# A change to a kernel

A Trainium2 kernel in raw Bass. Each change is traced through the code before it is run; then its result is given, and at the end why.

## The inputs

From the reference program:

~~~python
kernel_name = 'mk_gnn_preln_d1_gnn_r8_6d69e6'
~~~

The reference program's inputs, by name, type and shape:

~~~text
x: float32 [6250, 64]
src: int32 [200000]
dst: int32 [200000]
edge_attr_8: float32 [200000, 8]
L0_gnn_pp_W1: float32 [64, 64]
L0_gnn_pp_b1: float32 [64]
L0_gnn_pp_W2: float32 [64, 64]
L0_gnn_pp_b2: float32 [64]
L0_gnn_pi_W1: float32 [128, 64]
L0_gnn_pi_b1: float32 [64]
L0_gnn_pi_W2: float32 [64, 64]
L0_gnn_pi_b2: float32 [64]
L0_gnn_pi_W3: float32 [64, 512]
L0_gnn_ii_W1: float32 [64, 64]
L0_gnn_ii_b1: float32 [64]
L0_gnn_ii_W2: float32 [64, 64]
L0_gnn_ii_b2: float32 [64]
~~~

## The kernel

This version passes the check below. Parts that the changes do not touch are left out, as marked.

~~~python
from contextlib import ExitStack
import numpy as np
import concourse.bass as bass
from concourse import mybir
def program(nc, x, src, dst, edge_attr, pp_W1, pp_b1, pp_W2, pp_b2, pi_W1, pi_b1, pi_W2, pi_b2, pi_W3,
            ii_W1, ii_b1, ii_W2, ii_b2, out, u_tab, v_tab, loc_tab):
    f32, i32, u32, bf16 = mybir.dt.float32, mybir.dt.int32, mybir.dt.uint32, mybir.dt.bfloat16
    ALU, ACT, AX = mybir.AluOpType, mybir.ActivationFunctionType, mybir.AxisListType
    N, D = x.shape
    E, NB = edge_attr.shape
    P = 128
    EPS = 1e-5
    NPP = 50
    NP = N // NPP
    PAIRS = NPP // 2
    CHUNKS = [(q, min(4, PAIRS - q)) for q in range(0, PAIRS, 4)]
    NC = len(CHUNKS)
    HALF = 24
    X_CUTS = [0, 8, 24, 50]
    ON_ACT = (5, 6)
    SHARES = (slice(0, 112), slice(112, NP))
    TILES = 4
    GE = P * TILES
    FULL = E // GE
    PART = (E - FULL * GE) // TILES
    NG = FULL + 1
    RB = 4
    RQ = -(-NG // RB)
    W = P // 3
    BW = 512
    NBLK = -(-N // BW)
    F = NB * D
    FC = F // P
    NBT = TILES * NB
    QT = P // TILES
    UR = 8
    VR = 4
    HR = 4
    BR = 8
    BT = 4
    PIECE = 16
    PIECES = -(-FULL // PIECE)
    LD = 8
    UN = UR
    LOOP_END = NG // UN * UN
    VPR = 4
    assert NP * NPP == N and PART * TILES + FULL * GE == E and F == FC * P and NG <= PIECE * PIECES
    assert 3 * NB <= QT == 32 and UN % BR == 0 and 2 * D == P and RQ <= P
    ctx = ExitStack()
    with ctx:
        def sb(name, shape, dt=f32):
            return ctx.enter_context(nc.sbuf_tensor(name, shape, dt))
        def sem(name):
            return ctx.enter_context(nc.semaphore(name))
        def sems(name, n):
            return [sem(f"{name}{i}") for i in range(n)]
        x_sb = sb("x_sb", [NP, NPP * D])
        basis = sb("basis", [P, NG * NBT])
        src_e = sb("src_e", [P, NG * TILES], i32)
        loc_e = sb("loc_e", [P, NG * TILES])
        dst_e = loc_e[:, :].bitcast(i32)
        base_row = sb("base_row", [1, NG], i32)
        acc_all = sb("acc_all", [P, NBLK * BW])
        acc = acc_all[0:D + 1, :]
        ident = sb("ident", [P, P])
        ident_b = sb("ident_b", [P, P], bf16)
# ... lines 67 to 71 left out
        g_sb = sb("g_sb", [P, FC, D])
        w_out = sb("w_out", [D + 1, D])
        z_bias = sb("z_bias", [P, 1])
        s_bias = sb("s_bias", [P, 1])
# ... lines 76 to 81 left out
        st_sb = sb("st_sb", [P, 2, GE])
        b_parts = sb("b_parts", [P, 2 * PIECE, TILES, QT], bf16)
        b_rest = sb("b_rest", [P, PIECE, TILES, NB])
        bt_sb = sb("bt_sb", [P, BR, P], bf16)
        o_sb = sb("o_sb", [P, 2, FC, GE])
# ... lines 87 to 101 left out
        wt = sb("wt", [D, 3, D])
        a12 = sb("a12", [D, 2, D])
        w3t = sb("w3t", [D, F])
        b2col = sb("b2col", [D, 1])
        pb1col = sb("pb1col", [D, 1])
        b2row = sb("b2row", [1, D])
        uvw = sb("uvw", [P, 2, P])
        stats = sb("stats", [NP, 7, NPP])
        rowst = sb("rowst", [RQ, 5, RB])
        span1 = sb("span1", [1, 1])
        ones1 = sb("ones1", [1, P])
        zero1 = sb("zero1", [P, 1])
        dst_raw = sb("dst_raw", [RQ, RB, GE], i32)
        loc_rows = sb("loc_rows", [RQ, RB, TILES, P], bf16)
        a_t = acc_all[:, 0:PAIRS * NP]
        v_parts = acc_all[0:NP, PAIRS * NP:PAIRS * NP + VPR * 12 * D].bitcast(bf16).rearrange(
            "p (r i w d) -> p r i w d", r=VPR, w=3, d=D)
        h_t = st_sb[:, :, 0:4 * NP]
        u_out = basis[0:NP, 8 * PIECE * NBT:8 * PIECE * NBT + NPP * D].rearrange("p (i d) -> p i d", d=D)
        v_rest = loc_bc[0:NP].rearrange("p r e -> p (r e)").bitcast(f32).rearrange("p (r i d) -> p r i d", r=2, d=D)
        node_area = o_sb[0:NP, :, :, :].rearrange("p a c e -> p (a c e)")
        xn = node_area[:, 0:NPP * D].rearrange("p (i d) -> p i d", d=D)
        bn = node_area[:, NPP * D:NPP * (D + 6)].rearrange("p (i s) -> p i s", s=6)
        spread_ps = ctx.enter_context(nc.psum_tensor("spread_ps", [P, TILES, FC * P], f32))
        bank = [spread_ps[:, i, :] for i in range(TILES)] + [
            ctx.enter_context(nc.psum_tensor(f"bank{i}", [P, 512], f32))[:, :] for i in range(TILES, 8)]
        s_ps = [bank[4][:, 0:2 * P], bank[5][:, 0:2 * P]]
        z_ps, t_ps = bank[6][:, 0:2 * P], bank[6][:, 2 * P:2 * P + TILES * D]
        seg_ps = bank[7][0:D + 1, 0:W]
        blk_ps = bank[7][0:D + 1, :]
        x_in = sems("x_in", len(X_CUTS) - 1)
        w1_in = sem("w1_in")
        w2_in = sem("w2_in")
        weights_in = sem("weights_in")
        padded = sem("padded")
        consts = sem("consts")
        rows_in = sem("rows_in")
        first = sem("first")
        var_made = sem("var_made")
# ... lines 141 to 191 left out
        seg_ready = sem("seg_ready")
        acc_done = sem("acc_done")
        g_idx = sem("g_idx")
        g_rows = sem("g_rows")
# ... lines 196 to 201 left out
        g_z = sem("g_z")
        g_tt = sem("g_tt")
        g_tps = sem("g_tps")
        g_t = sem("g_t")
        g_hot = sem("g_hot")
        g_seg = sem("g_seg")
        acc_ready = sem("acc_ready")
        y_ps = sem("y_ps")
        y_ready = sem("y_ready")
        stored = sem("stored")
        block = ctx.enter_context(nc.Block())
        def nodes_of(c):
            q0, n = CHUNKS[c]
            return slice(2 * q0, 2 * (q0 + n)), 2 * n
        def ld_count(k):
            return 32 * (k // LD + 1)
        V_STORES = [32 * len(range(i, NC, VPR)) for i in range(VPR)]
        N_WEIGHTS = 8
        STEPS = range(NG + 5)
        def has(g):
            return 0 <= g < NG
        @block.sync
        def _(sp):
            xv = x.rearrange("(p i) d -> p (i d)", i=NPP)
            for k, (lo, hi) in enumerate(zip(X_CUTS, X_CUTS[1:])):
                for some in SHARES:
                    sp.dma_start(x_sb[some, lo * D:hi * D], xv[some, lo * D:hi * D]).then_inc(x_in[k], 16)
            edges = edge_attr[0:FULL * GE, :].rearrange("(g p j) b -> p g (j b)", p=P, j=TILES)
            bv = basis[:, :].rearrange("p (g f) -> p g f", f=NBT)
            ids = lambda of: of[0:FULL * GE].rearrange("(g p j) -> p g j", p=P, j=TILES)
            src_to = src_e[:, :].rearrange("p (g j) -> p g j", j=TILES)
            dst_to = dst_e.rearrange("p (g j) -> p g j", j=TILES)
            rest = lambda of: of[FULL * GE:E].rearrange("(p j) -> p j", j=TILES)
            def cut_of(k):
                return slice(k * PIECE, min((k + 1) * PIECE, FULL))
            def load_src(k):
                sp.dma_start(src_to[:, cut_of(k), :], ids(src)[:, cut_of(k), :]).then_inc(ld[k % LD], 16)
            def load_basis(k):
                sp.dma_start(bv[:, cut_of(k), :], edges[:, cut_of(k), :]).then_inc(ld[k % LD], 16)
            def load_last():
                sp.dma_start(src_e[0:PART, FULL * TILES:], rest(src)).then_inc(last_in, 16)
                sp.dma_start(basis[0:PART, FULL * NBT:], edge_attr[FULL * GE:E, :].rearrange(
                    "(p j) b -> p (j b)", j=TILES)).then_inc(last_in, 16)
# ... lines 245 to 263 left out
            load_basis(1)
            u_v = u_tab.rearrange("(p i) d -> p i d", i=NPP)
            v_v = v_tab.rearrange("(p i) w d -> p i (w d)", i=NPP)
            for c in range(NC):
                i, n = nodes_of(c)
                sp.wait_ge(u_ready, c + 1)
                for some in SHARES:
                    sp.dma_start(u_v[some, i, :], u_out[some, i, :]).then_inc(u_stored, 16)
            sp.wait_ge(loc_made, 1)
            sp.dma_start(loc_tab.rearrange("(b q) e -> q b e", b=RB),
                         loc_rows[:, :, :, :].rearrange("q b j p -> q b (j p)")).then_inc(loc_stored, 16)
            for c in range(NC):
                i, n = nodes_of(c)
                sp.wait_ge(v_ready, c + 1)
                for some in SHARES:
                    sp.dma_start(v_v[some, i, :], v_parts[some, c % VPR, 0:n, :, :].rearrange("p i w d -> p i (w d)")
                                 ).then_inc(v_stored[c % VPR], 16)
            sp.wait_ge(base_read, 1)
            sp.wait_ge(flag_ready, 1)
            is_fast = sp.value_load(fast[0:1, 0:1], min_val=0, max_val=1)
            for i in range(VPR):
                sp.wait_ge(v_stored[i], V_STORES[i])
            sp.wait_ge(loc_stored, 16)
            sp.wait_ge(u_stored, 32 * NC)
            with sp.If(is_fast):
                for n in range(NG):
                    if has(n):
                        g = n
                        k = g // PIECE + 2
                        if g % PIECE == 0 and k < PIECES:
                            if k >= LD:
                                sp.wait_ge(part1, k - LD + 1)
                            load_src(k)
                            load_basis(k)
                        if g == (PIECES - 2) * PIECE:
                            load_last()
                        start = sp.value_load(base_row[0:1, g:g + 1], min_val=0, max_val=N - W)
                        if g >= VR:
                            sp.wait_ge(hot_t_ready, g - VR + 1)
                        sp.dma_start(loc_bc[0:3 * W, g % VR, :], loc_tab[g:g + 1, :].to_broadcast(
                            [3 * W, GE])).then_inc(loc_in[g % VR], 16)
                        if g >= VR:
                            sp.wait_ge(s_ready, g - VR + 1)
                        sp.dma_start(v_win[:, g % VR, :], v_tab[bass.ds(start, W), :, :].rearrange("n w d -> w n d")
                                     ).then_inc(v_in[g % VR], 16)
            with sp.Else():
                for k in range(PIECES):
                    if k >= LD:
                        sp.wait_ge(ld[k % LD], ld_count(k - LD))
                    if k >= 2:
                        load_src(k)
                        load_basis(k)
                    sp.dma_start(dst_to[:, cut_of(k), :], ids(dst)[:, cut_of(k), :]).then_inc(cols_in, 16)
                load_last()
                sp.dma_start(dst_e[0:PART, FULL * TILES:], rest(dst)).then_inc(cols_in, 16)
            ov = out.rearrange("(p i) d -> p (i d)", i=NPP)
            cuts = [0, 3, 6, 7]
            for lo, hi in zip(cuts, cuts[1:]):
                cols = slice(lo * 8 * D, min(hi * 8, NPP) * D)
                sp.wait_ge(y_ready, hi)
                for some in SHARES:
                    sp.dma_start(ov[some, cols], x_sb[some, cols]).then_inc(stored, 16)
            sp.wait_ge(stored, 96)
        @block.gpsimd
        def _(pool):
            nc.gpsimd.memset(w1[:], 0.0)
            nc.gpsimd.memset(dst_raw[:, RB - 1, :], N)
            pool.drain().then_inc(padded, 1)
            nc.gpsimd.memset(ident[:], 0.0)
            pool.drain()
            nc.gpsimd.affine_select(out=ident[:], in_=ident[:], compare_op=ALU.not_equal, fill=1.0, base=0,
                                    pattern=[[-1, P]], channel_multiplier=1)
            nc.gpsimd.memset(ones1[:], 1.0)
            nc.gpsimd.memset(zero1[:], 0.0)
            nc.gpsimd.memset(uvw[:], 0.0)
            nc.gpsimd.iota(iota_i[:, 0:1], pattern=[[0, 1]], base=0, channel_multiplier=1)
            pool.drain().then_inc(consts, 1)
            nc.gpsimd.iota(iota_f[:], pattern=[[1, BW]], base=0, channel_multiplier=0,
                           allow_small_or_imprecise_dtypes=True)
            nc.gpsimd.memset(b_parts[:], 0.0)
            nc.gpsimd.memset(t_sb[:], 1.0)
            nc.gpsimd.memset(basis[:, FULL * NBT:], 0.0)
            nc.gpsimd.memset(src_e[:, FULL * TILES:], 0)
            nc.gpsimd.memset(dst_e[:, FULL * TILES:], N)
            pool.drain().then_inc(consts, 1)
            pool.wait_ge(flag_ready, 1)
            is_fast = pool.value_load(fast[0:1, 0:1], min_val=0, max_val=1)
            pool.wait_ge(u_stored, 32 * NC)
            with pool.If(is_fast):
                for g in range(NG):
                    k = g // PIECE
                    if g == FULL:
                        pool.wait_ge(last_in, 32)
                    if g % PIECE == 0:
                        pool.wait_ge(ld[k % LD], ld_count(k))
                    if g >= UR:
                        pool.wait_ge(s_ready, g - UR + 1)
                    for j in range(TILES):
                        pool.indirect_dma_start(
                            out=u_rows[:, g % UR, j, :], out_offset=None, in_=u_tab[:, :],
                            in_offset=bass.IndirectOffsetOnAxis(
                                ap=src_e[:, g * TILES + j:g * TILES + j + 1].bitcast(u32), axis=0),
                        ).then_inc(u_in[g % UR], 16)
            with pool.Else():
                for i in range(VPR):
                    pool.wait_ge(v_stored[i], V_STORES[i])
                v_lines = v_tab.rearrange("n w d -> n (w d)")
                with pool.Fori(0, NG) as g:
                    pool.wait_ge(g_idx, g + 1)
                    pool.sem_inc(held, 1)
                    for j in range(TILES):
                        pool.indirect_dma_start(
                            out=u_rows[:, 0, j, :], out_offset=None, in_=u_tab[:, :],
                            in_offset=bass.IndirectOffsetOnAxis(ap=idx_u[:, j:j + 1].bitcast(u32), axis=0),
                        ).then_inc(g_rows, 16)
                        pool.indirect_dma_start(
                            out=v_rows[:, j, :, :].rearrange("p w d -> p (w d)"), out_offset=None, in_=v_lines,
                            in_offset=bass.IndirectOffsetOnAxis(ap=idx_v[:, j:j + 1].bitcast(u32), axis=0),
                        ).then_inc(g_rows, 16)
        @block.scalar
        def _(act):
# ... lines 385 to 394 left out
            def root(h):
                i = (slice(0, HALF), slice(HALF, NPP))[h]
                act.wait_ge(var_made, h + 1)
                nc.scalar.activation(stats[:, 4, i], stats[:, 3, i], ACT.Sqrt).then_inc(sq_done, 1)
            def norm(c, h):
                act.wait_ge(scales, h + 1)
                i, n = nodes_of(c)
                for k in range(i.start, i.stop):
                    last = nc.scalar.activation(xn[:, k, :], x3[:, k, :], ACT.Identity, bias=stats[:, 6, k:k + 1],
                                                scale=stats[:, 5, k:k + 1])
                last.then_inc(normed_a, 1)
            def relu(c):
                n = CHUNKS[c][1] * NP
                act.wait_ge(ht_ps_ready, c + 1)
                if c >= 2:
                    act.wait_ge(a_ps_ready, c - 1)
                nc.scalar.activation(h_t[:, c % 2, 0:n], bank[c % 2][:, 0:n], ACT.Relu).then_inc(ht_ready, 1)
            def tanh(c):
                q0, n = CHUNKS[c]
                act.wait_ge(a_ps_ready, c + 1)
                nc.scalar.activation(a_t[:, q0 * NP:(q0 + n) * NP], bank[2 + c % 2][:, 0:n * NP], ACT.Tanh,
                                     bias=b1col[:, 0:1]).then_inc(a_ready, 1)
# ... lines 417 to 441 left out
            def v_one(c):
                n = 2 * CHUNKS[c][1]
                act.wait_ge(v_ps_ready, c + 1)
                if c >= VPR:
                    act.wait_ge(v_stored[c % VPR], 32 * (c // VPR))
                nc.scalar.copy(v_parts[:, c % VPR, 0:n, 0, :],
                               bank[c % 4][0:NP, 0:n * D].rearrange("p (i d) -> p i d", d=D)).then_inc(v_first, 1)
            def v_two(c):
                n = 2 * CHUNKS[c][1]
                act.wait_ge(v_rested, c + 1)
                nc.scalar.copy(v_parts[:, c % VPR, 0:n, 1, :], v_rest[:, c % 2, 0:n, :]).then_inc(v_second, 1)
            def places(b):
                return nc.scalar.activation(loc_rows[:, b, :, :].rearrange("q a (j e) -> q a j e", j=TILES),
                                            dst_raw[:, b, :].rearrange("q (a e j) -> q a j e", a=TILES, j=TILES),
                                            ACT.Identity, bias=rowst[:, 4, b:b + 1])
            act.wait_ge(rows_done, 1)
            for c in range(NC + 1):
# ... lines 459 to 464 left out
                if c == RB - 1:
                    act.drain().then_inc(loc_made, 1)
                if c == 1:
                    act.wait_ge(wprep_pe, 4)
# ... lines 469 to 474 left out
            for i in range(VPR):
                act.wait_ge(v_stored[i], V_STORES[i])
            nc.scalar.copy(acc, zero1[0:D + 1, 0:1].to_broadcast([D + 1, NBLK * BW])).then_inc(acc_zero, 1)
            act.wait_ge(flag_ready, 1)
            is_fast = act.value_load(fast[0:1, 0:1], min_val=0, max_val=1)
            def tanh_z(r):
                return nc.scalar.activation(tt_sb[:, r, :], z_ps, ACT.Tanh, bias=z_bias[:, 0:1])
            def copy_t(r):
                return nc.scalar.copy(t_sb[:, r, :, 0:D].rearrange("p (h q) c -> p q h c", h=2),
                                      t_ps.rearrange("p (q h c) -> p q h c", q=2, h=2))
            def copy_st(r):
                tiles = st_sb[:, r, :].rearrange("p (a q j e) -> p j q a e", a=TILES, q=2, j=2)
                for j in range(2):
                    part = slice(j * D, (j + 1) * D)
                    for h in range(2):
                        last = nc.scalar.activation(tiles[h * D:(h + 1) * D, j], s_ps[r][part].rearrange(
                            "p (q a e) -> p q a e", q=2, a=TILES), ACT.Identity, bias=s_bias[part, 0:1])
                return last
# ... lines 493 to 509 left out
            with act.Else():
                with act.Fori(0, NG) as g:
                    act.wait_ge(g_ps, g + 1)
                    copy_st(0)
                    act.drain().then_inc(g_st, 1)
                    act.wait_ge(g_z, g + 1)
                    tanh_z(0).then_inc(g_tt, 1)
# ... lines 517 to 519 left out
        def _(dve):
            x3 = x_sb[:, :].rearrange("p (i d) -> p i d", d=D)
            def bn_stats(i):
                for k in i:
                    last = nc.vector.bn_stats(bn[:, k, :], x3[:, k, :])
                return last
            def variance(h):
# ... lines 527 to 535 left out
                dve.drain()
                nc.vector.tensor_tensor(stats[:, 3, i], stats[:, 2, i], stats[:, 1, i], ALU.add).then_inc(var_made, 1)
                nc.vector.tensor_scalar(stats[:, 0, i], stats[:, 0, i], 0.5, None, ALU.mult)
            def scale(h):
                i = (slice(0, HALF), slice(HALF, NPP))[h]
                dve.wait_ge(sq_done, h + 1)
                nc.vector.reciprocal(stats[:, 5, i], stats[:, 4, i])
                dve.drain()
                nc.vector.scalar_tensor_tensor(out=stats[:, 6, i], in0=stats[:, 0, i], scalar=-1.0,
                                               in1=stats[:, 5, i], op0=ALU.mult, op1=ALU.mult).then_inc(scales, 1)
            def norm(c):
                i, n = nodes_of(c)
                wide = [NP, n, D]
                nc.vector.tensor_tensor(xn[:, i, :], x3[:, i, :], stats[:, 0, i].unsqueeze(2).to_broadcast(wide),
                                        ALU.subtract)
                dve.drain()
                nc.vector.tensor_tensor(xn[:, i, :], xn[:, i, :], stats[:, 5, i].unsqueeze(2).to_broadcast(wide),
                                        ALU.mult).then_inc(normed_v, 1)
            def u_copy(c):
                i, n = nodes_of(c)
                dve.wait_ge(u_ps_ready, c + 1)
                nc.vector.tensor_copy(u_out[:, i, :], bank[4 + c % 2][0:NP, 0:n * D].rearrange(
                    "p (i d) -> p i d", d=D)).then_inc(u_ready, 1)
# ... lines 559 to 586 left out
            dve.wait_ge(rows_in, 48)
            nc.vector.tensor_reduce(out=rowst[:, 0, :], in_=dst_raw[:], axis=AX.X, op=ALU.min)
            dve.drain()
            nc.vector.tensor_scalar(rowst[:, 2, :], rowst[:, 0, :], float(N - W), None, ALU.min)
            u_copy(1)
            dve.drain()
            nc.vector.tensor_reduce(out=rowst[:, 1, :], in_=dst_raw[:], axis=AX.X, op=ALU.max)
            nc.vector.tensor_scalar(rowst[:, 4, :], rowst[:, 2, :], -1.0, None, ALU.mult)
            u_copy(2)
            dve.drain()
            nc.vector.tensor_reduce(
                out=rowst[FULL - (RB - 1) * RQ:FULL - (RB - 1) * RQ + 1, 1, RB - 1:RB],
                in_=dst_raw[FULL - (RB - 1) * RQ:FULL - (RB - 1) * RQ + 1, RB - 1, 0:E - FULL * GE],
                axis=AX.X, op=ALU.max)
            dve.drain()
            nc.vector.tensor_tensor(rowst[:, 3, :], rowst[:, 1, :], rowst[:, 2, :], ALU.subtract
                                    ).then_inc(rows_done, 1)
            nc.vector.tensor_tensor(iota_p[:, 0:1], iota_p[:, 0:1], iota_p[:, 1:2], ALU.subtract)
            u_copy(3)
            dve.wait_ge(consts, 2)
            nc.vector.tensor_scalar(spread[:], iota_f[:, 0:NB].unsqueeze(2).to_broadcast([P, NB, D]),
                                    iota_8[:, 0:1], None, ALU.is_equal).then_inc(made, 1)
            u_copy(4)
            u_copy(5)
            u_copy(6)
            dve.wait_ge(starts_ps, 1)
            nc.vector.tensor_reduce(out=span1[:, 0:1], in_=bank[3][0:1, 0:NG], axis=AX.X, op=ALU.max)
            dve.drain()
            nc.vector.tensor_scalar(fast[:], span1[:, 0:1], float(W), None, ALU.is_lt).then_inc(flag_ready, 1)
            nc.vector.tensor_copy(base_row[:], bank[2][0:1, 0:NG]).then_inc(base_read, 1)
            dve.wait_ge(flag_ready, 1)
            is_fast = dve.value_load(fast[0:1, 0:1], min_val=0, max_val=1)
            def v_less(c):
                n = 2 * CHUNKS[c][1]
                dve.wait_ge(v_first, c + 1)
                if c >= 2:
                    dve.wait_ge(v_ready, c - 1)
                nc.vector.tensor_tensor(v_rest[:, c % 2, 0:n, :], bank[c % 4][0:NP, 0:n * D].rearrange(
                    "p (i d) -> p i d", d=D), v_parts[:, c % VPR, 0:n, 0, :], ALU.subtract).then_inc(v_rested, 1)
            def v_three(c):
                n = 2 * CHUNKS[c][1]
                dve.wait_ge(v_second, c + 1)
                nc.vector.tensor_tensor(v_parts[:, c % VPR, 0:n, 2, :], v_rest[:, c % 2, 0:n, :],
                                        v_parts[:, c % VPR, 0:n, 1, :], ALU.subtract).then_inc(v_ready, 1)
# ... lines 631 to 635 left out
            def products(r):
                return nc.vector.tensor_tensor(
                    o_sb[:, r, :, :].rearrange("p c (j e) -> p j c e", j=TILES),
                    st_sb[:, r, :].rearrange("p (j e) -> p j e", j=TILES).unsqueeze(2).to_broadcast(
                        [P, TILES, FC, P]),
                    spread_ps[:, :, :].rearrange("p j (c e) -> p j c e", c=FC), ALU.mult)
            def span_of(k):
                return min(PIECE, NG - k * PIECE)
            def parts_of(k):
                return b_parts[:, k % 2 * PIECE:k % 2 * PIECE + span_of(k), :, :]
            def rest_of(k):
                return b_rest[:, 0:span_of(k), :, :]
            def basis_of(k):
                return basis[:, k * PIECE * NBT:(k * PIECE + span_of(k)) * NBT].rearrange(
                    "p (g t b) -> p g t b", t=TILES, b=NB)
            def split_first(k):
                dve.wait_ge(ld[k % LD], ld_count(k))
                if k == PIECES - 1:
                    dve.wait_ge(last_in, 32)
                if k >= 2:
                    dve.wait_ge(turned, (k - 1) * (PIECE // BT))
                nc.vector.tensor_copy(parts_of(k)[:, :, :, 0:NB], basis_of(k)).then_inc(part1, 1)
            def split_less(k):
                dve.wait_ge(part1, k + 1)
                nc.vector.tensor_tensor(rest_of(k), basis_of(k), parts_of(k)[:, :, :, 0:NB], ALU.subtract
                                        ).then_inc(part1r, 1)
            def split_second(k):
                dve.wait_ge(part1r, k + 1)
                nc.vector.tensor_copy(parts_of(k)[:, :, :, NB:2 * NB], rest_of(k)).then_inc(part2, 1)
            def split_third(k):
                dve.wait_ge(part2, k + 1)
                nc.vector.tensor_tensor(parts_of(k)[:, :, :, 2 * NB:3 * NB], rest_of(k),
                                        parts_of(k)[:, :, :, NB:2 * NB], ALU.subtract).then_inc(part3, 1)
            def turn(m):
                g = m * BT
                dve.wait_ge(part3, g // PIECE + 1)
                if g >= BR:
                    dve.wait_ge(spread_ready, g - BR + BT)
                nc.vector.transpose(
                    bt_sb[:, g % BR:g % BR + BT, :].rearrange("p g e -> p (g e)"),
                    b_parts[:, g % (2 * PIECE):g % (2 * PIECE) + BT, :, :].rearrange("p g t q -> p (g t q)")
                ).then_inc(turned, 1)
            def places():
                dve.wait_ge(loc_ps, 1)
                for a in range(TILES):
                    last = nc.vector.tensor_copy(loc_e[:, :].rearrange("p (g a) -> p a g", a=TILES)[:, a],
                                                 bank[4 + a][:, 0:NG])
                last.then_inc(loc_ready, 1)
            def pick_t(g):
                dve.wait_ge(loc_in[g % VR], 16 * (g // VR + 1))
                if g >= 2:
                    dve.wait_ge(s_ready, g - 1)
                nc.vector.tensor_scalar(hot_t[:, g % 2, :], loc_bc[0:3 * W, g % VR, :], iota_p[0:3 * W, 0:1], None,
                                        ALU.is_equal).then_inc(hot_t_ready, 1)
            with dve.If(is_fast):
                split_first(0)
                split_less(0)
                split_second(0)
                split_third(0)
                turn(0)
                places()
                pick_t(0)
                for n in STEPS:
                    if n == 4:
                        dve.wait_ge(acc_zero, 1)
                    if has(n - 4):
                        g = n - 4
                        start = dve.value_load(base_row[0:1, g:g + 1], min_val=0, max_val=N - W)
                        window = acc_all[0:D + 1, bass.ds(start, W)]
                        if g >= 1:
                            dve.wait_ge(acc_done, g)
                        dve.wait_ge(seg_ready, g + 1)
                        nc.vector.tensor_tensor(window, window, seg_ps, ALU.add).then_inc(acc_done, 1)
                    k = n // PIECE + 1
                    if k < PIECES:
                        if n % PIECE == 6:
                            split_first(k)
                        if n % PIECE == 8:
                            split_less(k)
                        if n % PIECE == 10:
                            split_second(k)
                        if n % PIECE == 12:
                            split_third(k)
                    if n % BT == 2 and has(n + 2):
                        turn((n + 2) // BT)
                    if has(n + 1):
# ... lines 722 to 732 left out
                            ALU.is_equal).then_inc(hot_ready, 1)
                    if has(n - 1):
                        g = n - 1
                        dve.wait_ge(st_ready, g + 1)
                        if g >= 2:
                            dve.wait_ge(z_ready, g - 1)
                        dve.wait_ge(spread_ready, g + 1)
                        products(g % 2).then_inc(o_ready, 1)
                dve.wait_ge(acc_done, NG)
            with dve.Else():
                for k in range(PIECES - LD, PIECES):
                    dve.wait_ge(ld[k % LD], ld_count(k))
                dve.wait_ge(last_in, 32)
                dve.wait_ge(cols_in, 16 * (PIECES + 1))
                dve.wait_ge(acc_zero, 1)
                dve.sem_inc(g_seg, 1)
                with dve.Fori(0, NG) as g:
                    nc.vector.tensor_copy(idx_u[:], src_e[:, bass.ds(g * TILES, TILES)])
                    nc.vector.tensor_copy(dcur[:], dst_e[:, bass.ds(g * TILES, TILES)])
# ... lines 752 to 758 left out
                    nc.vector.tensor_copy(parts[:, :, 0:NB], values)
                    dve.drain()
                    nc.vector.tensor_scalar(idx_v[:], dcur[:], float(N - 1), None, ALU.min).then_inc(g_idx, 1)
                    nc.vector.tensor_tensor(left, values, parts[:, :, 0:NB], ALU.subtract)
                    dve.drain()
                    nc.vector.tensor_copy(parts[:, :, NB:2 * NB], left)
                    dve.drain()
                    nc.vector.tensor_tensor(parts[:, :, 2 * NB:3 * NB], left, parts[:, :, NB:2 * NB], ALU.subtract)
                    dve.drain()
                    nc.vector.transpose(bt_sb[:, 0, :], parts.rearrange("p t q -> p (t q)")).then_inc(g_turned, 1)
                    dve.wait_ge(g_rows, (g + 1) * (2 * TILES * 16))
                    nc.vector.tensor_tensor(s_sb[:], u_rows[:, 0], v_rows[:, :, 0, :], ALU.add)
                    for w in (2, 1):
                        dve.drain()
                        last = nc.vector.tensor_tensor(s_sb[:], s_sb[:], v_rows[:, :, w, :], ALU.add)
                    last.then_inc(g_s, 1)
                    dve.wait_ge(g_st, g + 1)
# ... lines 776 to 778 left out
                    with dve.Fori(0, NBLK) as blk:
                        dve.wait_ge(g_seg, g * NBLK + blk + 1)
                        for j in range(TILES):
                            last = nc.vector.tensor_scalar(hot_blk[:, j, :], iota_f[:], dhot[:, j:j + 1], None,
                                                           ALU.is_equal)
                        last.then_inc(g_hot, 1)
                        dve.drain()
                        nc.vector.tensor_scalar(dhot[:], dhot[:], -float(BW), None, ALU.add)
                        dve.wait_ge(g_seg, g * NBLK + blk + 2)
                        block_sums = acc_all[0:D + 1, bass.ds(blk * BW, BW)]
                        nc.vector.tensor_tensor(block_sums, block_sums, blk_ps, ALU.add)
                        dve.drain()
            dve.drain().then_inc(acc_ready, 1)
            for c in range(7):
                n = min(8, NPP - 8 * c) * D
                dve.wait_ge(y_ps, c + 1)
                nc.vector.tensor_tensor(x_sb[:, c * 512:c * 512 + n], x_sb[:, c * 512:c * 512 + n],
                                        bank[c][0:NP, 0:n], ALU.add).then_inc(y_ready, 1)
        @block.tensor
        def _(pe):
            TWICE = (slice(0, D), slice(D, P))
            def transposes(c):
                q0, n = CHUNKS[c]
                if c in ON_ACT:
                    pe.wait_ge(normed_a, ON_ACT.index(c) + 1)
                else:
                    pe.wait_ge(normed_v, len([k for k in range(c) if k not in ON_ACT]) + 1)
                if c >= 2:
                    pe.wait_ge(ht_ready, c - 1)
                for q in range(n):
                    last = nc.tensor.transpose(
                        bank[c % 2][:, q * NP:(q + 1) * NP],
                        xn[:, 2 * (q0 + q):2 * (q0 + q) + 2, :].rearrange("p i d -> p (i d)"), ident[0:NP, 0:NP])
                last.then_inc(ht_ps_ready, 1)
            def layer1(c):
                n = CHUNKS[c][1] * NP
                pe.wait_ge(ht_ready, c + 1)
                if c >= 2:
                    pe.wait_ge(a_ready, c - 1)
                if c == 0:
                    pe.wait_ge(w1_in, 48)
                nc.tensor.matmul(bank[2 + c % 2][:, 0:n], w1[:], h_t[:, c % 2, 0:n], start=True,
                                 stop=True).then_inc(a_ps_ready, 1)
            def layer2(c, side, to):
                q0, n = CHUNKS[c]
                for q in range(n):
                    last = nc.tensor.matmul(
                        to[0:NP, q * 2 * D:(q + 1) * 2 * D].rearrange("p (i d) -> p i d", d=D),
                        a_t[:, (q0 + q) * NP:(q0 + q + 1) * NP], uvw[:, :, side * D:(side + 1) * D],
                        start=True, stop=True)
                return last
            def u_rows_of(c):
                pe.wait_ge(a_ready, c + 1)
                if c == 0:
                    pe.wait_ge(wprep_act, 3)
                if c >= 2:
                    pe.wait_ge(u_ready, c - 1)
                layer2(c, 0, bank[4 + c % 2]).then_inc(u_ps_ready, 1)
            def v_rows_of(c):
                if c >= 4:
                    pe.wait_ge(v_rested, c - 3)
                layer2(c, 1, bank[c % 4]).then_inc(v_ps_ready, 1)
# ... lines 841 to 911 left out
            is_fast = pe.value_load(fast[0:1, 0:1], min_val=0, max_val=1)
            def has_group(n, u, lag, first, last_pass):
                if first:
                    return u >= lag
                return not last_pass or n + u - lag < NG
            def sum_v(u):
                for q in range(2):
                    for j in range(2):
                        tile = 2 * q + j
                        nc.tensor.matmul(
                            s_ps[u % 2][TWICE[j], q * P:(q + 1) * P].rearrange("k (a e) -> k a e", a=TILES),
                            v_win[:, u % VR, :],
                            hot_t[:, u % 2, :].rearrange("w (a t e) -> w t a e", a=TILES, t=TILES)[:, tile],
                            start=(q == 0), stop=False)
            def place_rows(rows, r, alone):
                for q in range(2):
                    last = nc.tensor.matmul(s_ps[r][:, q * P:(q + 1) * P],
                                            rows[:, 2 * q:2 * q + 2, :].rearrange("p j k -> p (j k)"), ident[:],
                                            start=alone and q == 0, stop=(q == 1))
                return last
            def spread_basis(r):
                for c in range(FC):
                    for a in range(TILES):
                        q = slice(QT * a, QT * a + 3 * NB)
                        last = nc.tensor.matmul(spread_ps[:, a, c * P:(c + 1) * P],
                                                spread[q, 2 * c:2 * c + 2, :].rearrange("p b k -> p (b k)"),
                                                bt_sb[q, r, :], start=True, stop=True)
                return last
            def z_group(r):
                for c in range(FC):
                    for h in range(2):
                        last = nc.tensor.matmul(z_ps[h * D:(h + 1) * D, 0:2 * P], g_sb[:, c, :],
                                                o_sb[:, r, c, 2 * h * P:(2 * h + 2) * P],
                                                start=(c == 0), stop=(c == FC - 1))
                return last
            def t_transposes(r):
                for q in range(2):
                    last = nc.tensor.transpose(t_ps[:, q * P:(q + 1) * P], tt_sb[:, r, q * P:(q + 1) * P], ident[:])
                return last
            def step(n, u, first, last_pass):
                def of(lag):
                    return has_group(n, u, lag, first, last_pass)
                def seen(lag, more=0):
                    return n + (u - lag + 1 + more)
                if of(0):
                    pe.wait_ge(v_in[u % VR], n * (16 // VR) + 16 * (u // VR + 1))
                    pe.wait_ge(hot_t_ready, seen(0))
                    if of(2):
                        pe.wait_ge(st_ready, seen(2))
                    sum_v(u)
                    pe.wait_ge(u_in[u], n * (64 // UR) + 64)
                    place_rows(u_rows[:, u, :, :], u % 2, False).then_inc(s_ready, 1)
                if of(1):
                    if (u - 1) % BT == 0:
                        pe.wait_ge(turned, (n >> 2) + ((u - 1) // BT + 1))
                    if of(2):
                        pe.wait_ge(o_ready, seen(2))
                    spread_basis((u - 1) % BR).then_inc(spread_ready, 1)
                if of(2):
                    pe.wait_ge(o_ready, seen(2))
                    if of(3):
                        pe.wait_ge(t_ready, seen(3))
                    z_group(u % 2).then_inc(z_ready, 1)
                if of(3):
                    pe.wait_ge(t_ready, seen(3))
                    pe.wait_ge(hot_ready, seen(3))
                    if of(4):
                        pe.wait_ge(acc_done, seen(4))
                    for j in range(TILES):
                        last = nc.tensor.matmul(seg_ps, t_sb[:, (u - 3) % 2, j, :], hot[:, (u - 3) % HR, j, :],
                                                start=(j == 0), stop=(j == TILES - 1))
                    last.then_inc(seg_ready, 1)
                if of(2):
                    pe.wait_ge(tt_ready, seen(2))
                    t_transposes(u % 2).then_inc(t_ps_ready, 1)
            with pe.If(is_fast):
                pe.wait_ge(loc_ready, 1)
                for u in range(UN):
                    step(0, u, True, False)
                with pe.Fori(UN, LOOP_END, UN) as n:
                    for u in range(UN):
                        step(n, u, False, False)
                for n in range(LOOP_END, NG + 5, UN):
                    for u in range(UN):
                        step(n, u, False, True)
            with pe.Else():
                with pe.Fori(0, NG) as g:
                    pe.wait_ge(g_s, g + 1)
                    place_rows(s_sb, 0, True).then_inc(g_ps, 1)
                    pe.wait_ge(g_turned, g + 1)
                    spread_basis(0).then_inc(g_spread, 1)
# ... lines 1003 to 1005 left out
                    t_transposes(0).then_inc(g_tps, 1)
                    pe.wait_ge(g_t, g + 1)
                    pe.sem_inc(held, 1)
                    with pe.Fori(0, NBLK) as blk:
                        pe.wait_ge(g_hot, g * NBLK + blk + 1)
                        for j in range(TILES):
                            last = nc.tensor.matmul(blk_ps, t_sb[:, 0, j, :], hot_blk[:, j, :],
                                                    start=(j == 0), stop=(j == TILES - 1))
                        last.then_inc(g_seg, 1)
            pe.wait_ge(acc_ready, 1)
            nodes = acc[:, 0:N].rearrange("c (p i) -> c i p", i=NPP)
            for c in range(7):
                for i in range(8 * c, min(8 * c + 8, NPP)):
                    for part in (slice(0, D), slice(D, NP)):
                        last = nc.tensor.matmul(bank[c][part, (i - 8 * c) * D:(i - 8 * c + 1) * D],
                                                nodes[:, i, part], w_out[:], start=True, stop=True)
                last.then_inc(y_ps, 1)
NAMES = ["x", "src", "dst", "edge_attr_8"] + ["L0_gnn_" + n for n in (
    "pp_W1", "pp_b1", "pp_W2", "pp_b2", "pi_W1", "pi_b1", "pi_W2", "pi_b2", "pi_W3", "ii_W1", "ii_b1", "ii_W2",
    "ii_b2")]
def kernel(**inputs):
    import concourse.bacc as bacc
    from concourse.bass_utils import run_bass_kernel_spmd
    nc = bacc.Bacc("TRN2", target_bir_lowering=False, num_devices=1)
    arrays = {n: np.ascontiguousarray(inputs[n]) for n in NAMES}
    aps = [nc.dram_tensor(n, arrays[n].shape, mybir.dt.from_np(arrays[n].dtype), kind="ExternalInput").ap()
# ... lines 1032 to 1034 left out
    out = nc.dram_tensor("out", (n_nodes, d), f32, kind="ExternalOutput").ap()
    u_tab = nc.dram_tensor("u_tab", (n_nodes, d), f32).ap()
    v_tab = nc.dram_tensor("v_tab", (n_nodes, 3, d), mybir.dt.bfloat16).ap()
    loc_tab = nc.dram_tensor("loc_tab", (392, 512), mybir.dt.bfloat16).ap()
    program(nc, *aps, out, u_tab, v_tab, loc_tab)
    r = run_bass_kernel_spmd(nc, [arrays], core_ids=[0])
    return r.results[0]["out"]
~~~

## The check

Each version is built for the chip and then run in the instruction-level simulator with its race detector on. The run must end, and the outputs must be finite and agree with the reference within bounds. A version can fail by a data race, a semaphore race, a deadlock, NaN or inf, wrong values, a read of memory that it has not written, or a refusal by the build. The simulator fills memory that was never written with NaN and refuses most reads of bytes that still belong to an earlier tile. The race detector takes semaphore waits and drains, with what follows from them, as order. Queue order serves between TensorE's matmuls and transposes, except in the row-tile case below; on another engine it does not order a compute instruction's write after an earlier compute instruction's read, whatever the distance. It also counts as data races, when nothing orders them, two engines on one PSUM bank and 32-partition quadrant, reads included; two matmuls from different row tiles of one tiling mode into one bank and quadrant; and two Pool instructions in which different Q7 cores both read or both write the same 16 partitions, the cores being counted from each operand's start partition. A wait on an engine's compute instruction covers its earlier compute instructions. Most reads of SBUF or PSUM bytes last written under another tensor's name are refused, padding included.

## Change 1, to the kernel above

~~~diff
--- before.py
+++ after.py
@@ -42,8 +42,15 @@
     PIECES = -(-FULL // PIECE)
     LD = 8
     UN = UR
-    LOOP_END = NG // UN * UN
+    EARLY = N // 5 * 4
+    EPP, LPP = EARLY // NP, (N - EARLY) // NP
+    SLICE = 7
+    BATCHES = -(-EPP // SLICE)
+    LATE_G = NG - 33
+    Y_STEP = LATE_G + 6
+    LOOP_END = Y_STEP // UN * UN
     VPR = 4
+    assert EPP * NP == EARLY and LPP * NP == N - EARLY and LPP == 10 and Y_STEP + 4 * BATCHES < NG + 4
     assert NP * NPP == N and PART * TILES + FULL * GE == E and F == FC * P and NG <= PIECE * PIECES
     assert 3 * NB <= QT == 32 and UN % BR == 0 and 2 * D == P and RQ <= P
     ctx = ExitStack()
@@ -108,7 +115,7 @@
         uvw = sb("uvw", [P, 2, P])
         stats = sb("stats", [NP, 7, NPP])
         rowst = sb("rowst", [RQ, 5, RB])
-        span1 = sb("span1", [1, 1])
+        span1 = sb("span1", [1, 2])
         ones1 = sb("ones1", [1, P])
         zero1 = sb("zero1", [P, 1])
         dst_raw = sb("dst_raw", [RQ, RB, GE], i32)
@@ -128,6 +135,7 @@
         s_ps = [bank[4][:, 0:2 * P], bank[5][:, 0:2 * P]]
         z_ps, t_ps = bank[6][:, 0:2 * P], bank[6][:, 2 * P:2 * P + TILES * D]
         seg_ps = bank[7][0:D + 1, 0:W]
+        y_area = bank[7][0:NP, D:D + SLICE * D]
         blk_ps = bank[7][0:D + 1, :]
         x_in = sems("x_in", len(X_CUTS) - 1)
         w1_in = sem("w1_in")
@@ -208,6 +216,7 @@
         acc_ready = sem("acc_ready")
         y_ps = sem("y_ps")
         y_ready = sem("y_ready")
+        x_again = sem("x_again")
         stored = sem("stored")
         block = ctx.enter_context(nc.Block())
         def nodes_of(c):
@@ -218,6 +227,8 @@
         V_STORES = [32 * len(range(i, NC, VPR)) for i in range(VPR)]
         N_WEIGHTS = 8
         STEPS = range(NG + 5)
+        def slices_of(b):
+            return range(SLICE * b, min(SLICE * b + SLICE, EPP))
         def has(g):
             return 0 <= g < NG
         @block.sync
@@ -285,6 +296,18 @@
                 sp.wait_ge(v_stored[i], V_STORES[i])
             sp.wait_ge(loc_stored, 16)
             sp.wait_ge(u_stored, 32 * NC)
+            def load_x():
+                sides = [(0, EPP, x[0:EARLY, :]), (EPP, NPP, x[EARLY:N, :])]
+                for lo, hi, of in sides:
+                    for some in SHARES:
+                        sp.dma_start(x_sb[some, lo * D:hi * D], of.rearrange("(p i) d -> p (i d)", i=hi - lo)[some, :]
+                                     ).then_inc(x_again, 16)
+            oe = out[0:EARLY, :].rearrange("(p i) d -> p (i d)", i=EPP)
+            ol = out[EARLY:N, :].rearrange("(p i) d -> p (i d)", i=LPP)
+            def store_early(lo, hi):
+                cols = slice(lo * D, hi * D)
+                for some in SHARES:
+                    sp.dma_start(oe[some, cols], x_sb[some, cols]).then_inc(stored, 16)
             with sp.If(is_fast):
                 for n in range(NG):
                     if has(n):
@@ -297,6 +320,11 @@
                             load_basis(k)
                         if g == (PIECES - 2) * PIECE:
                             load_last()
+                        if g == PIECE // 2:
+                            load_x()
+                        if g == NG - 6:
+                            sp.wait_ge(y_ready, 4)
+                            store_early(0, 4 * SLICE)
                         start = sp.value_load(base_row[0:1, g:g + 1], min_val=0, max_val=N - W)
                         if g >= VR:
                             sp.wait_ge(hot_t_ready, g - VR + 1)
@@ -316,14 +344,17 @@
                     sp.dma_start(dst_to[:, cut_of(k), :], ids(dst)[:, cut_of(k), :]).then_inc(cols_in, 16)
                 load_last()
                 sp.dma_start(dst_e[0:PART, FULL * TILES:], rest(dst)).then_inc(cols_in, 16)
-            ov = out.rearrange("(p i) d -> p (i d)", i=NPP)
-            cuts = [0, 3, 6, 7]
-            for lo, hi in zip(cuts, cuts[1:]):
-                cols = slice(lo * 8 * D, min(hi * 8, NPP) * D)
-                sp.wait_ge(y_ready, hi)
+                load_x()
+                sp.wait_ge(y_ready, 4)
+                store_early(0, 4 * SLICE)
+            sp.wait_ge(y_ready, BATCHES)
+            store_early(4 * SLICE, EPP)
+            for b in range(2):
+                cols = slice(b * LPP // 2 * D, (b + 1) * LPP // 2 * D)
+                sp.wait_ge(y_ready, BATCHES + b + 1)
                 for some in SHARES:
-                    sp.dma_start(ov[some, cols], x_sb[some, cols]).then_inc(stored, 16)
-            sp.wait_ge(stored, 96)
+                    sp.dma_start(ol[some, cols], x_sb[some, EPP * D:][:, cols]).then_inc(stored, 16)
+            sp.wait_ge(stored, 128)
         @block.gpsimd
         def _(pool):
             nc.gpsimd.memset(w1[:], 0.0)
@@ -611,6 +642,11 @@
             u_copy(6)
             dve.wait_ge(starts_ps, 1)
             nc.vector.tensor_reduce(out=span1[:, 0:1], in_=bank[3][0:1, 0:NG], axis=AX.X, op=ALU.max)
+            nc.vector.tensor_reduce(out=span1[:, 1:2], in_=bank[2][0:1, LATE_G:NG], axis=AX.X, op=ALU.min)
+            dve.drain()
+            nc.vector.tensor_scalar(span1[:, 1:2], span1[:, 1:2], float(EARLY), float(W), ALU.is_lt, ALU.mult)
+            dve.drain()
+            nc.vector.tensor_tensor(span1[:, 0:1], span1[:, 0:1], span1[:, 1:2], ALU.max)
             dve.drain()
             nc.vector.tensor_scalar(fast[:], span1[:, 0:1], float(W), None, ALU.is_lt).then_inc(flag_ready, 1)
             nc.vector.tensor_copy(base_row[:], bank[2][0:1, 0:NG]).then_inc(base_read, 1)
@@ -687,6 +723,11 @@
                     dve.wait_ge(s_ready, g - 1)
                 nc.vector.tensor_scalar(hot_t[:, g % 2, :], loc_bc[0:3 * W, g % VR, :], iota_p[0:3 * W, 0:1], None,
                                         ALU.is_equal).then_inc(hot_t_ready, 1)
+            def add_early(b):
+                cols = slice(slices_of(b).start * D, slices_of(b).stop * D)
+                dve.wait_ge(y_ps, b + 1)
+                nc.vector.tensor_tensor(x_sb[:, cols], x_sb[:, cols], y_area[:, 0:len(slices_of(b)) * D], ALU.add
+                                        ).then_inc(y_ready, 1)
             with dve.If(is_fast):
                 split_first(0)
                 split_less(0)
@@ -700,12 +741,17 @@
                         dve.wait_ge(acc_zero, 1)
                     if has(n - 4):
                         g = n - 4
-                        start = dve.value_load(base_row[0:1, g:g + 1], min_val=0, max_val=N - W)
+                        start = dve.value_load(base_row[0:1, g:g + 1], min_val=EARLY if g >= LATE_G else 0,
+                                               max_val=N - W)
                         window = acc_all[0:D + 1, bass.ds(start, W)]
                         if g >= 1:
                             dve.wait_ge(acc_done, g)
                         dve.wait_ge(seg_ready, g + 1)
                         nc.vector.tensor_tensor(window, window, seg_ps, ALU.add).then_inc(acc_done, 1)
+                    b = (n - Y_STEP) // 4 - 1
+                    if n >= Y_STEP + 4 and n % 4 == Y_STEP % 4 and b < BATCHES:
+                        dve.wait_ge(x_again, 64)
+                        add_early(b)
                     k = n // PIECE + 1
                     if k < PIECES:
                         if n % PIECE == 6:
@@ -739,6 +785,7 @@
                         dve.wait_ge(spread_ready, g + 1)
                         products(g % 2).then_inc(o_ready, 1)
                 dve.wait_ge(acc_done, NG)
+                dve.drain().then_inc(acc_ready, 1)
             with dve.Else():
                 for k in range(PIECES - LD, PIECES):
                     dve.wait_ge(ld[k % LD], ld_count(k))
@@ -788,12 +835,15 @@
                         block_sums = acc_all[0:D + 1, bass.ds(blk * BW, BW)]
                         nc.vector.tensor_tensor(block_sums, block_sums, blk_ps, ALU.add)
                         dve.drain()
-            dve.drain().then_inc(acc_ready, 1)
-            for c in range(7):
-                n = min(8, NPP - 8 * c) * D
-                dve.wait_ge(y_ps, c + 1)
-                nc.vector.tensor_tensor(x_sb[:, c * 512:c * 512 + n], x_sb[:, c * 512:c * 512 + n],
-                                        bank[c][0:NP, 0:n], ALU.add).then_inc(y_ready, 1)
+                dve.drain().then_inc(acc_ready, 1)
+                dve.wait_ge(x_again, 64)
+                for b in range(BATCHES):
+                    add_early(b)
+            for b in range(2):
+                cols = slice((EPP + b * LPP // 2) * D, (EPP + (b + 1) * LPP // 2) * D)
+                dve.wait_ge(y_ps, BATCHES + b + 1)
+                nc.vector.tensor_tensor(x_sb[:, cols], x_sb[:, cols], bank[b][0:NP, 0:LPP // 2 * D], ALU.add
+                                        ).then_inc(y_ready, 1)
         @block.tensor
         def _(pe):
             TWICE = (slice(0, D), slice(D, P))
@@ -948,6 +998,18 @@
                 for q in range(2):
                     last = nc.tensor.transpose(t_ps[:, q * P:(q + 1) * P], tt_sb[:, r, q * P:(q + 1) * P], ident[:])
                 return last
+            early = acc[:, 0:EARLY].rearrange("c (p i) -> c i p", i=EPP)
+            late = acc[:, EARLY:N].rearrange("c (p i) -> c i p", i=LPP)
+            def y_slice(to, sums):
+                for part in (slice(0, D), slice(D, NP)):
+                    last = nc.tensor.matmul(to[part, :], sums[:, part], w_out[:], start=True, stop=True)
+                return last
+            def y_early(b, r):
+                i = slices_of(b)
+                for k in i[2 * r:2 * r + 2]:
+                    last = y_slice(y_area[:, (k - i.start) * D:(k - i.start + 1) * D], early[:, k, :])
+                    if k == i.stop - 1:
+                        last.then_inc(y_ps, 1)
             def step(n, u, first, last_pass):
                 def of(lag):
                     return has_group(n, u, lag, first, last_pass)
@@ -977,6 +1039,12 @@
                     pe.wait_ge(hot_ready, seen(3))
                     if of(4):
                         pe.wait_ge(acc_done, seen(4))
+                    if last_pass:
+                        b, r = divmod(n + u - Y_STEP, 4)
+                        if r == 0 and 1 <= b <= BATCHES:
+                            pe.wait_ge(y_ready, b)
+                        if 0 <= b < BATCHES:
+                            y_early(b, r)
                     for j in range(TILES):
                         last = nc.tensor.matmul(seg_ps, t_sb[:, (u - 3) % 2, j, :], hot[:, (u - 3) % HR, j, :],
                                                 start=(j == 0), stop=(j == TILES - 1))
@@ -1012,13 +1080,16 @@
                             last = nc.tensor.matmul(blk_ps, t_sb[:, 0, j, :], hot_blk[:, j, :],
                                                     start=(j == 0), stop=(j == TILES - 1))
                         last.then_inc(g_seg, 1)
+                pe.wait_ge(acc_ready, 1)
+                for b in range(BATCHES):
+                    if b >= 1:
+                        pe.wait_ge(y_ready, b)
+                    for r in range(4):
+                        y_early(b, r)
             pe.wait_ge(acc_ready, 1)
-            nodes = acc[:, 0:N].rearrange("c (p i) -> c i p", i=NPP)
-            for c in range(7):
-                for i in range(8 * c, min(8 * c + 8, NPP)):
-                    for part in (slice(0, D), slice(D, NP)):
-                        last = nc.tensor.matmul(bank[c][part, (i - 8 * c) * D:(i - 8 * c + 1) * D],
-                                                nodes[:, i, part], w_out[:], start=True, stop=True)
+            for b in range(2):
+                for i in range(LPP // 2):
+                    last = y_slice(bank[b][0:NP, i * D:(i + 1) * D], late[:, b * LPP // 2 + i, :])
                 last.then_inc(y_ps, 1)
 NAMES = ["x", "src", "dst", "edge_attr_8"] + ["L0_gnn_" + n for n in (
     "pp_W1", "pp_b1", "pp_W2", "pp_b2", "pi_W1", "pi_b1", "pi_W2", "pi_b2", "pi_W3", "ii_W1", "ii_b1", "ii_W2",
~~~

### Trace

Step 1. Hunks in order.
- Constants: EARLY, EPP, LPP, SLICE, BATCHES, LATE_G and Y_STEP are added, LOOP_END is smaller, and an assert is added.
- `span1` grows to [1, 2]. `y_area` names bank 7, columns D to D+7D. `x_again` is a new semaphore, and `slices_of` a helper.
- SP: `load_x` rewrites x_sb in a two-part layout. Early stores come in the fast loop and after the slow one, and the tail stores change to a total of 128.
- DVE setup: a second reduce over bank 2, folded into `fast`.
- DVE main: `add_early`, a `min_val` on the window start, `acc_ready` moved into both branches, and a tail of two adds.
- PE: `y_slice` and `y_early`, a block in `step`, batches in the slow branch, and a tail on banks 0 and 1.

Step 2. Sizes. `loc_tab` has 392 rows, so RB*RQ = 392 and NG lies in 389..392. `2 * D == P` gives D = 64. NP = 125, N = 6250 and NG = 391 fit the printed asserts and serve as the example. Then EARLY = 5000, EPP = 40, LPP = 10, BATCHES = 6, LATE_G = 358, Y_STEP = 364 and LOOP_END = 360. The assert asks 364 + 24 = 388 < 395, which holds. EARLY = 40*NP for any NP, so the other terms hold too.

Step 3. Does the smaller LOOP_END lose steps? The Fori covers 8..359, and the Python loop starts at 360, 368, ..., 392, covering 360..399. `has_group` limits those by `n + u - lag < NG`. Steps 364..388 all fall in `last_pass`, where n is a Python integer, so `divmod` is static. At 360, b = -1 and both conditions fail.

Step 4. PSUM columns and bits. seg_ps is bank 7 columns 0:42, and y_area columns 64:512, exactly to the bank's end. Each `y_slice` matmul has start and stop true. The Trainium skill's PSUM page says a first matmul clears the written bits of the whole bank in its quadrants, not the data. Is a seg group ever open then? `y_early` is issued before `for j in range(TILES)` and never between its four matmuls, so none is. The seg group's own start clears the y bits, but y data stays and nothing accumulates on it.

Step 5. Bank 7, PE against DVE, step by step. At PE step 364: `pe.wait_ge(acc_done, seen(4))` is acc_done ≥ 361, so windows 0..360 have been added. Then y slices 0 and 1, then seg for group 361. DVE's next bank 7 read, window 361, waits seg_ready 362, after all of those. Steps 365 and 366 repeat this; step 367 writes slice 6 and increments y_ps to 1, followed by seg group 364.
DVE n = 368 waits seg_ready 365, adds window 364, then `add_early(0)` waits y_ps 1 and reads y_area. PE step 368 waits acc_done 365, then has b = 1, r = 0 and waits y_ready 1. Thus PE writes bank 7 again only after that read. The last batch has five slices (35..39): r = 2 issues 39 with the y_ps increment, r = 3 has an empty list. DVE n = 388 reads it after window 384, and PE step 388 has b = 6, r = 0 and waits y_ready 6. No pair is unordered.

Step 6. Row tiles in bank 7: seg has K = 128, y has K = 65, which exceeds a 64-row tile, so both use the full row height. Queue order serves between them. Output starts at partitions 0 and 64, as legal column tiles, with M = 64 and 61.

Step 7. Could PE read accumulator columns that DVE still changes? `early` covers columns 0..4999 (39 + 40*124 = 4999). Windows of groups up to 360 are done by step 364. Groups from 358 on start at ≥ EARLY when `fast` holds. The flag: the min over bank 2 columns 358:391, `is_lt` EARLY, times W; max with the span; `is_lt` W. A late base under 5000 gives at least 42 and so the slow branch. The register's `min_val=EARLY` agrees, so window ranges 5000..6250 and early columns do not meet, by value or by declared range. A group's minimum bounds all its destinations, so sums for early nodes are final.

Step 8. Flag arithmetic order. The two reduces write different columns of span1; a drain precedes the in-place `tensor_scalar`, another the in-place max, another the `fast` write. Bank 2 is readable there, since `base_row` copies it under the same `starts_ps` wait, and remains its last reader with `base_read`. Part of the PE prologue is left out; the last readers and their increments keep their places.

Step 9. Is x_sb overwritten under a reader? `load_x` is issued at g = 8, after `u_stored` 32*NC. SP has also waited for every u_ready. Each u copy follows u_ps_ready, which follows the transposes, which follow normed_v and normed_a for all chunks, so both norms have read x_sb. bn_stats is earlier on DVE than its last u copy. Four DMAs bring x_again to 64, and both branches wait 64 before the first add. The old values had to survive to the end, so no hidden alias can write x_sb.

Step 10. Layouts. Early: x_sb[p, k*D] holds node 40p + k; `early[:, k, :]` delivers column 40p + k; `oe` uses i = 40. Late: node 5000 + 10p + i in x_sb, `late` and `ol`. Late columns `b * LPP // 2 * D` are 0, 320, 640. `x_sb[some, EPP * D:][:, cols]` slices a view again, with the same offsets as DVE's adds.

Step 11. Deadlock through the SP wait at g = NG - 6 = 385 for y_ready 4? Groups up to 384 are already fed. y_ready 4 is add_early(3) at DVE n = 380, needing PE step 379 and picks up to 380. All are supplied. At DVE n = 368, PE step 367 needs acc_done 364, given at DVE n = 367, and o_ready 366, from products of group 365 at n = 366. The seg wait for window 364 already asked for step 367, so y_ps adds no new dependency. The chain advances.

Step 12. New early reads by PE: acc's zeros come from ACT; DVE waits `acc_zero` at n = 4, and PE's acc_done carries that. w_out was read after acc_ready formerly and is now read at step 364; its writer is left out. Were it written by a compute instruction of DVE or ACT in the prologue, acc_done and the z/t chain order it, since a wait on an engine's compute instruction covers its earlier compute instructions.

Step 13. Slow branch. DVE drains and raises acc_ready; PE waits, runs batch 0, and batch b waits y_ready b. DVE waits y_ps b + 1. blk_ps reads are drained before. SP calls load_x before its y_ready 4 wait, so x_again arrives. No cycle appears.

Step 14. Tail. Banks 0 and 1 held spread data; the last products are before the DVE drain raising acc_ready, and PE waits it. y_ps 7 and 8 pair with y_ready 7 and 8. Stores: two early calls of two, plus four late, is 8 * 16 = 128, matching the wait. DVE takes one PSUM input per add, 448 or 320 fp32 columns.

Step 15. Weighing. No fault is found. The riskiest new access is DVE's y_area read in bank 7 beside live seg matmuls; `pe.wait_ge(y_ready, b)` at r = 0, with seg_ready ahead of the read, closes it. The remaining doubt is the unseen writer of w_out. The forecast is that the version will pass.

Verdict before the run: it passes the check (chance of passing: 86 in 100).

### Result

The version passed the check. It also gave the right result on a Trainium2 chip.

## Why change 1 passed

A near version failed with a data race:

~~~text
PsumBankConflict: PSUM bank conflict (core 0): DVE READ(bank7) and the earlier PE WRITE(bank7) both use PSUM bank 7, partitions 0-31, and nothing orders them: the earlier instruction is PE instruction #13228 and engine DVE is only synchronized with PE instructions through #13223.
Prior Instruction I-28860 :  PE Matmult out=[dt.float32@bank7_set+128:[[512, 64], [1, 64]]] in=[dt.float32@w_out_set:[[64, 65], [1, 64]], dt.float32@acc_all_set+1:[[6656, 65], [40, 64]]] start_tensor_calc=True stop_tensor_calc=True tile_size=(128, 64) tile_position=(0, 0) 
[cut]
~~~

From that version to this one:

~~~diff
--- before.py
+++ after.py
@@ -1007,6 +1007,4 @@
             def y_early(b, r):
                 i = slices_of(b)
-                if r == 0 and b >= 1:
-                    pe.wait_ge(y_ready, b)
                 for k in i[2 * r:2 * r + 2]:
                     last = y_slice(y_area[:, (k - i.start) * D:(k - i.start + 1) * D], early[:, k, :])
@@ -1042,4 +1040,10 @@
                     if of(4):
                         pe.wait_ge(acc_done, seen(4))
+                    if last_pass:
+                        b, r = divmod(n + u - Y_STEP, 4)
+                        if r == 0 and 1 <= b <= BATCHES:
+                            pe.wait_ge(y_ready, b)
+                        if 0 <= b < BATCHES:
+                            y_early(b, r)
                     for j in range(TILES):
                         last = nc.tensor.matmul(seg_ps, t_sb[:, (u - 3) % 2, j, :], hot[:, (u - 3) % HR, j, :],
@@ -1049,8 +1053,4 @@
                     pe.wait_ge(tt_ready, seen(2))
                     t_transposes(u % 2).then_inc(t_ps_ready, 1)
-                if last_pass and Y_STEP <= n + u < Y_STEP + 4 * BATCHES:
-                    if n + u == Y_STEP:
-                        pe.wait_ge(acc_done, LATE_G)
-                    y_early((n + u - Y_STEP) // 4, (n + u - Y_STEP) % 4)
             with pe.If(is_fast):
                 pe.wait_ge(loc_ready, 1)
@@ -1083,4 +1083,6 @@
                 pe.wait_ge(acc_ready, 1)
                 for b in range(BATCHES):
+                    if b >= 1:
+                        pe.wait_ge(y_ready, b)
                     for r in range(4):
                         y_early(b, r)
~~~

The easiest place to break is bank 7, which holds both `seg_ps` and `y_area`. The near version issued `y_early` at the end of `step`, after `last.then_inc(seg_ready, 1)` and the transposes. That increment frees DVE to read `seg_ps` for the window add, so the y matmuls wrote the bank beside that read.

The message shows this. The write at `bank7_set+128` with `acc_all_set+1` is slice k = 1 of batch 0, issued at Y_STEP. DVE is synchronized only through #13223, five instructions before #13228. The DVE read is likely the add of that step's window.

The deciding rule is that PE and DVE may not share a bank and quadrant unordered, whatever the columns. The skill's PSUM page states it, and the message applies it.

Here `y_early` stands after `pe.wait_ge(acc_done, seen(4))` and before the seg matmuls. With the example NG = 391, step 364 waits acc_done 361, so window 360 has been read. DVE's next bank 7 read waits seg_ready 362, raised by a later PE instruction. When DVE also reads `y_area`, `pe.wait_ge(y_ready, b)` at r = 0 holds PE back, from b = 1 to b = 6. The near version's `pe.wait_ge(acc_done, LATE_G)` covered the accumulator columns, but not the bank 7 read that the step's `seg_ready` increment had just released.

The trace in hindsight. The forecast was right, and its cause too. Step 5 decided it: step 364, acc_done 361, y before seg, then y_ready 1 at step 368 and y_ready 6 at step 388 all recount correctly. 

Step 12 rested on the left-out writer of `w_out`; the pass settles that doubt for the input run. Step 6 took K = 128 for seg without the printed shape of `t_sb`; the message's `tile_size=(128, 64)` confirms the full height for the y matmul only. Step 9 inferred, from the old code's need, that nothing else writes `x_sb`. NG = 391 and N = 6250 follow from the printed shapes of `src` and `x`. The message's write at Y_STEP lies in the fast branch, which the same flag code chooses here, so step 13 is not confirmed.

To carry over. When new matmuls are put into a PSUM bank that another engine already reads each step, check where they stand relative to the increment that releases that read: they belong after the wait for the previous read and before the next release, even if the columns are disjoint.
